# A change to a kernel

A Trainium2 kernel in Tile. Each change is traced through the code before it is run; then its result is given, and at the end why.

## The inputs

From the reference program:

~~~python
kernel_name = 'mk_adaln_ffn_d2_seqx_r8_5d5998'
~~~

The reference program's inputs, by name, type and shape:

~~~text
x: float32 [64, 32, 512]
itok_B_8_3872: int32 [64]
itok_B_2_6: int32 [64]
L0_cond_log_dt: float32 [32]
L0_cond_C: float32 [32, 64, 2]
L0_cond_log_A_real: float32 [32, 64]
L0_cond_A_imag: float32 [32, 64]
L0_cond_D: float32 [32]
L0_ffn_weight: float32 [512, 512]
L0_ffn_lora_A: float32 [8, 512, 16]
L0_ffn_lora_B: float32 [8, 16, 512]
L0_ffn_gw1: float32 [32, 512]
L0_ffn_gb1: float32 [32]
L0_ffn_ln_gamma: float32 [32]
L0_ffn_ln_beta: float32 [32]
L0_ffn_gw2: float32 [8, 32]
L0_ffn_gb2: float32 [8]
L1_cond_W_gate: float32 [1376, 512]
L1_cond_W_up: float32 [1376, 512]
L1_cond_W_down: float32 [512, 1376]
L1_cond_A_gate: float32 [1, 16, 16, 512]
L1_cond_B_gate: float32 [1, 16, 1376, 16]
L1_cond_A_up: float32 [1, 16, 16, 512]
L1_cond_B_up: float32 [1, 16, 1376, 16]
L1_cond_A_down: float32 [1, 16, 16, 1376]
L1_cond_B_down: float32 [1, 16, 512, 16]
L1_ffn_gate_w: float32 [16, 512]
L1_ffn_w_gate_up: float32 [16, 256, 512]
L1_ffn_w_down: float32 [16, 512, 128]
L1_ffn_shared_w_gate_up: float32 [1024, 512]
L1_ffn_shared_w_down: float32 [512, 512]
~~~

## The kernel

This version passes the check below. Parts that the changes do not touch are left out, as marked.

~~~python
from contextlib import ExitStack
import numpy as np
import concourse.bass as bass
import concourse.tile as tile
from concourse import mybir
from concourse._compat import with_exitstack
F32 = mybir.dt.float32
I32 = mybir.dt.int32
AF = mybir.ActivationFunctionType
ALU = mybir.AluOpType
AX = mybir.AxisListType
PSUM = bass.MemoryType.PSUM
DRAM = bass.MemoryType.DRAM
P = 128
B, H, L = 64, 32, 512
NS = 64
TB, NTB = 512, 4
HB = TB // B
NC = L // P
NT = B * H // P
E0, R0, G0 = 8, 16, 32
CAP = int(3.0 * B * H / E0)
F, NF = 1376, 11
E1 = 16
NS1 = 4
NTE = 47
NTU = 42
NA, NB = 16, 32
NQ = NA + NB
KW = 640
SLOT = 1536
GB = 8
NG, TG = B // GB, GB * H
HG = GB // 2
RK = 16
TW = HG * RK // 2
DW = L // 2 + 2 * TW
FP = NF * P
NJ = (NF + 1) // 2
NQ_A = NC + NJ
AW = 2 * RK * NQ_A
TWO_PI_HI = 6.28125
TWO_PI_LO = 2.0 * np.pi - 6.28125
LN2_HI = 0.693145751953125
LN2_LO = np.log(2.0) - 0.693145751953125
MAGIC = 12582912.0
EDGE = 3.1415925
C_ID, C_ONE, C_POS, C_L, C_R = 0, 128, 256, 304, 308
C_SGN, C_B1, C_B2, C_IOTA = 310, 311, 315, 319
C_OWN = 335
C_HALF = 339
NCONST = 355
D_UP, D_COL, D_TOK = 0, 128, 256
NDISP = 272
def _constants():
# ... lines 56 to 58 left out
    c[:, C_ONE : C_ONE + P] = 1.0
    c[:, C_POS : C_POS + NA] = NB * np.arange(NA)
    c[:, C_POS + NA : C_POS + NQ] = np.arange(NB)
    for j in range(NC):
        c[:, C_L + j] = j * P + p
    c[:, C_R] = p % RK
    c[:, C_OWN : C_OWN + HG] = 0.5 * (p[:, None] % HG == np.arange(HG))
    for which in range(2):
        for half in range(2):
            at = C_HALF + (which * 2 + half) * HG
            mine = (p // RK % 2 == which ^ half)[:, None] & (p[:, None] // (2 * RK) == np.arange(HG))
            c[:, at : at + HG] = 0.5 * mine
    c[:, C_SGN] = np.where(p < NS, 1.0, -1.0)
    for at, phase in ((C_B1, p < NS), (C_B2, p >= NS)):
        beta = np.where(phase, np.pi / 2, 0.0)
        c[:, at] = beta
        c[:, at + 1] = beta / (2 * np.pi)
        c[:, at + 2] = -EDGE - beta
        c[:, at + 3] = EDGE - beta
    c[:, C_IOTA : C_IOTA + E1] = E1 - np.arange(E1)
    d = np.zeros((P, NDISP), np.float32)
    d[:, D_UP : D_UP + P] = p[:, None] < p[None, :]
    d[:, D_COL : D_COL + P] = p
    n = np.arange(NT)
    h, b = n % NTB * HB + p[:, None] // 16, n // NTB * 16 + p[:, None] % 16
    d[:, D_TOK : D_TOK + NT] = b // HG * P + h * HG + b % HG
    return c, d
@with_exitstack
def kernel_body(ctx: ExitStack, tc: tile.TileContext, a: dict, out: bass.AP):
    nc = tc.nc
    mm, tt, ts = nc.tensor.matmul, nc.vector.tensor_tensor, nc.vector.tensor_scalar
    stt, red = nc.vector.scalar_tensor_tensor, nc.vector.tensor_reduce
    const = ctx.enter_context(tc.tile_pool(name="const", bufs=1))
    keep = ctx.enter_context(tc.tile_pool(name="keep", bufs=1, side="right"))
    dram = ctx.enter_context(tc.tile_pool(name="dram", bufs=1, space=DRAM))
    ps_mm = ctx.enter_context(tc.tile_pool(name="ps_mm", bufs=2, space=PSUM))
    ps_td = ctx.enter_context(tc.tile_pool(name="ps_td", bufs=2, space=PSUM))
    ps_acc = ctx.enter_context(tc.tile_pool(name="ps_acc", bufs=4, space=PSUM))
    def bank(pool, name):
        return pool.tile([P, TB], F32, tag="bank", name=name)
    def over(x, n):
        return x.unsqueeze(2).to_broadcast([x.shape[0], x.shape[1], n])
    def rows(x, n):
        return x.unsqueeze(1).to_broadcast([x.shape[0], n, x.shape[1]])
    cst = const.tile([P, NCONST], F32, name="cst")
    s4 = const.tile([P, 5, H], F32, name="s4")
    nc.sync.dma_start(s4, a["s4"])
    nc.sync.dma_start(cst, a["cst"])
    dsk = const.tile([1, H], F32, name="dsk")
    nc.gpsimd.dma_start(dsk, a["dskip"])
    ints = const.tile([P, 2, B], I32, name="ints")
    nc.gpsimd.dma_start(ints[:, 0, :], a["length"].partition_broadcast(P))
    nc.gpsimd.dma_start(ints[:, 1, :], a["lora_idx"].partition_broadcast(P))
    row0 = const.tile([P, 3 * G0 + E0], F32, name="row0")
    nc.gpsimd.dma_start(row0, a["row0"].partition_broadcast(P))
    gw2 = const.tile([G0, E0], F32, name="gw2")
    nc.gpsimd.dma_start(gw2, a["gw2"])
    ag = const.tile([P, NC, G0 + P], F32, name="ag")
    nc.gpsimd.dma_start(ag, a["ag"])
    gw = const.tile([P, NC, E1], F32, name="gw")
    nc.gpsimd.dma_start(gw, a["gw"])
    ident = cst[:, C_ID : C_ID + P]
    ones = cst[:, C_ONE : C_ONE + P]
    def col(i):
        return cst[:, i : i + 1]
    def top2(v, oh, best, low, pool):
        t, n = v.shape[1], v.shape[2]
        iota = rows(cst[:, C_IOTA : C_IOTA + n], t)
        at = pool.tile([P, t], F32, tag="top_at", name="top_at")
        cand = pool.tile([P, t, n], F32, tag="top_cand", name="top_cand")
        rest = pool.tile([P, t, n], F32, tag="top_rest", name="top_rest")
        for k in range(2):
            x = v if k == 0 else rest
            red(best[:, k, :], x, AX.X, ALU.max)
            tt(cand, x, over(best[:, k, :], n), ALU.is_equal)
            tt(cand, cand, iota, ALU.mult)
            red(at, cand, AX.X, ALU.max)
            tt(oh[:, k, :, :], cand, over(at, n), ALU.is_equal)
            if k == 0:
                stt(rest, oh[:, 0, :, :], low, v, ALU.mult, ALU.add)
    xall = keep.tile([P, NC, H, B], F32, name="xall")
    xT = [xall[:, :, tb * HB : (tb + 1) * HB, :] for tb in range(NTB)]
    xT = [x.rearrange("p c h b -> p c (h b)") for x in xT]
    nc.sync.dma_start(xT[0], a["xT"][0])
    first = ExitStack()
    wl0 = first.enter_context(tc.tile_pool(name="wl0", bufs=1))
    w0 = wl0.tile([P, NC + 1, L], F32, name="w0")
    nc.sync.dma_start(w0, a["w0"])
    kpad = dram.tile([H, KW], F32, name="kpad")
    intf = const.tile([P, 2, B], F32, name="intf")
    mlen = const.tile([P, NC, B], F32, name="mlen")
    by_hand = {mybir.EngineType.PE, mybir.EngineType.DVE, mybir.EngineType.Activation}
    ordered = ExitStack()
    ordered.enter_context(tc.manual_schedule(engines=by_hand))
    cond = ExitStack()
    wcond = cond.enter_context(tc.tile_pool(name="wcond", bufs=1, side="right"))
    lora = cond.enter_context(tc.tile_pool(name="lora", bufs=2, side="right"))
    wc = wcond.tile([P, NF, 2 * L], F32, name="wc")
    wn = wcond.tile([P, NF, 2, DW], F32, name="wn")
    room = [
        [lora.tile([P, 2 * FP], F32, tag="wb", name="kgen"), 2 * FP],
        [lora.tile([P, 2, NC, P], F32, tag="wr", name="kgen_more", bufs=1).rearrange("p k c t -> p (k c t)"), NC * 2 * P],
    ]
    def small(n=H):
        part = next(r for r in room if r[1] >= n)
        part[1] -= n
        return part[0][:, part[1] : part[1] + n]
    def by_head(n, k):
        return small(n * k).rearrange("p (n k) -> p n k", k=k)
    zero = small(P - 1)[:H]
    nc.gpsimd.memset(zero, 0.0)
    nc.gpsimd.dma_start(kpad[:, 0 : P - 1], zero)
    def exp_parts(x, n):
        k, r, m = small(n), small(n), small(n)
        s = small(n).bitcast(I32)
        ts(k, x, float(np.log2(np.e)), -126.0, ALU.mult, ALU.max)
        ts(k, k, 126.0, MAGIC, ALU.min, ALU.add)
        ts(k, k, MAGIC, None, ALU.subtract)
        stt(r, k, -LN2_HI, x, ALU.mult, ALU.add)
        stt(r, k, -LN2_LO, r, ALU.mult, ALU.add)
        ts(m, r, 1.0 / 5040, None, ALU.mult)
        for c in (1.0 / 720, 1.0 / 120, 1.0 / 24, 1.0 / 6, 0.5, 1.0):
            stt(m, m, c, r, ALU.add, ALU.mult)
        ts(s, k, 127.0, 8388608.0, ALU.add, ALU.mult)
        return m, s.bitcast(F32)
    def reduced(o, theta, k, at):
        if at is None:
            ts(k, theta, 1.0 / (2 * np.pi), MAGIC, ALU.mult, ALU.add)
            ts(k, k, MAGIC, None, ALU.subtract)
        else:
            ts(k, theta, 1.0 / (2 * np.pi), col(at + 1), ALU.mult, ALU.add)
            ts(k, k, MAGIC, MAGIC, ALU.add, ALU.subtract)
        stt(o, k, -TWO_PI_HI, theta, ALU.mult, ALU.add)
        stt(o, k, -TWO_PI_LO, o, ALU.mult, ALU.add)
        if at is None:
            ts(o, o, -EDGE, EDGE, ALU.max, ALU.min)
        else:
            ts(o, o, col(at + 2), col(at + 3), ALU.max, ALU.min)
    def taken(o, at):
        if at is None:
            nc.scalar.activation(o, o, AF.Sin)
        else:
            nc.scalar.activation(o, o, AF.Sin, bias=col(at))
    a_im, c_both = s4[:, 2, :], s4[:, 3:5, :]
    start = small(1)
    nc.vector.memset(start, 0.0)
    nc.scalar.activation(start, start, AF.Exp)
    m, s = exp_parts(s4[:, 0:2, :].rearrange("p c h -> p (c h)"), 2 * H)
    dta = small(2 * H)
    stt(dta, m, 1.0, s, ALU.add, ALU.mult)
    dt, a_re = dta[:, 0:H], dta[:, H : 2 * H]
    im, nre = small(), small()
    tt(im, a_im, dt, ALU.mult)
    stt(nre, a_re, -1.0, dt, ALU.mult, ALU.mult)
    pos = cst[:, C_POS : C_POS + NQ]
    dec, th, kk, sn1 = (by_head(HB, NQ) for _ in range(4))
    kk2, sn2 = by_head(HB, NA), by_head(HB, NA)
    th3, k3, sn3 = (by_head(2, H) for _ in range(3))
    ksb = by_head(HB, NB)
    p_re, q_im = small(), small()
    class Kernels:
        def __init__(self, q):
            self.q, self.hs = q, slice(q * HB, (q + 1) * HB)
        def decays(self):
            tt(dec, over(nre[:, self.hs], NQ), rows(pos, HB), ALU.mult)
            nc.scalar.activation(dec, dec, AF.Exp)
        def angles(self):
            tt(th, over(im[:, self.hs], NQ), rows(pos, HB), ALU.mult)
            reduced(sn1, th, kk, C_B1)
        def more_angles(self):
            reduced(sn2, th[:, :, 0:NA], kk2, C_B2)
        def sines(self):
            taken(sn1, C_B1)
            taken(sn2, C_B2)
        def weighed(self):
            hs = self.hs
            tt(sn1[:, :, NA:NQ], sn1[:, :, NA:NQ], dec[:, :, NA:NQ], ALU.mult)
            self.wk = kk2
            tt(self.wk, sn1[:, :, 0:NA], over(p_re[:, hs], NA), ALU.mult)
            tt(sn2, sn2, over(q_im[:, hs], NA), ALU.mult)
            tt(self.wk, self.wk, sn2, ALU.add)
            tt(self.wk, self.wk, dec[:, :, 0:NA], ALU.mult)
        def products(self):
            self.kp = bank(ps_td, f"kp_{self.q}")
            for i in range(HB):
                mm(self.kp[:NA, i * NB : (i + 1) * NB], self.wk[:, i, :], sn1[:, i, NA:NQ], start=True, stop=True)
        def to_memory(self):
            hs = self.hs
            nc.vector.tensor_copy(ksb[:NA], self.kp[:NA, 0 : HB * NB].rearrange("a (h b) -> a h b", b=NB))
            tt(ksb[0:1, :, 0], ksb[0:1, :, 0], dsk[:, hs], ALU.add)
            to = kpad[hs, P - 1 : P - 1 + L].rearrange("h (a b) -> a h b", b=NB)
            nc.scalar.dma_start(to, ksb[:NA])
        def steps(self):
            return [
                lambda: (self.decays(), self.angles()),
                lambda: (self.more_angles(), self.sines()),
                self.weighed,
                self.products,
                self.to_memory,
            ]
    early = Kernels(0)
    early.decays()
    nc.vector.tensor_copy(th3[:, 0, :], im)
    ts(th3[:, 1, :], im, 0.5, None, ALU.mult)
    reduced(sn3, th3, k3, None)
    taken(sn3, None)
    early.angles()
    early.more_angles()
    early.sines()
    m, s = exp_parts(nre, H)
    e1, t0, t1 = small(), small(), small()
    tt(e1, m, s, ALU.mult)
    stt(e1, s, -1.0, e1, ALU.add, ALU.add)
    cm1, n_re, n_im = small(), small(), small()
    stt(cm1, sn3[:, 1, :], -2.0, sn3[:, 1, :], ALU.mult, ALU.mult)
    stt(n_re, cm1, 1.0, e1, ALU.add, ALU.mult)
    tt(n_re, n_re, cm1, ALU.add)
    stt(n_im, e1, 1.0, sn3[:, 0, :], ALU.add, ALU.mult)
    def product(out, x, re, im, sign=1):
        tt(by_re, x, rows(re, 2), ALU.mult)
        tt(by_im, x, rows(im, 2), ALU.mult)
        parts = by_re[:, 0, :], by_im[:, 1, :]
        tt(out[0], *parts[::sign], ALU.subtract)
        tt(out[1], by_re[:, 1, :], by_im[:, 0, :], ALU.add)
    v, by_re, by_im = (by_head(2, H) for _ in range(3))
    product((v[:, 0, :], v[:, 1, :]), c_both, n_re, n_im)
    rden = small()
    tt(t0, a_re, a_re, ALU.mult)
    tt(t1, a_im, a_im, ALU.mult)
    tt(t0, t0, t1, ALU.add)
    nc.vector.reciprocal(rden, t0)
    ts(rden, rden, 2.0, None, ALU.mult)
    product((t0, t1), v, a_re, a_im, -1)
    stt(p_re, t0, col(C_SGN), rden, ALU.mult, ALU.mult)
    tt(q_im, t1, rden, ALU.mult)
    early.weighed()
    early.products()
    nc.vector.tensor_copy(intf, ints)
    early.to_memory()
    for j in range(NC):
        ts(mlen[:, j, :], intf[:, 0, :], col(C_L + j), None, ALU.is_gt)
    row_a, row_b = const.tile([P, B], I32, name="row_a"), const.tile([P, 2, NG], I32, name="row_b")
    own = const.tile([P, 2, NG], I32, name="own")
    rows_f = const.tile([P, B + 2 * NG], F32, name="rows_f")
    nc.gpsimd.dma_start(own, a["lora_own"])
    def table_rows():
        ts(rows_f[:, 0:B], intf[:, 1, :], float(P), col(C_L), ALU.mult, ALU.add)
        nc.vector.tensor_copy(row_a, rows_f[:, 0:B])
        nc.vector.tensor_copy(rows_f[:, B:], own.rearrange("p k g -> p (k g)"))
        ts(rows_f[:, B:], rows_f[:, B:], float(RK), col(C_R), ALU.mult, ALU.add)
        nc.vector.tensor_copy(row_b.rearrange("p k g -> p (k g)"), rows_f[:, B:])
    def adapters(g):
        wa = lora.tile([P, GB, AW], F32, tag="wa", name=f"wa_{g}", bufs=1)
        for b in range(GB):
            at = bass.IndirectOffsetOnAxis(ap=row_a[:, g * GB + b : g * GB + b + 1], axis=0)
            last = nc.gpsimd.indirect_dma_start(wa[:, b, :], None, a[f"la{b // HG}"], at)
        wb = lora.tile([P, 2 * FP], F32, tag="wb", name=f"wb_{g}")
        wd = lora.tile([P, L], F32, tag="wd", name=f"wd_{g}")
        with tc.issue_after(last.ins):
            for which in range(2):
                at = bass.IndirectOffsetOnAxis(ap=row_b[:, which, g : g + 1], axis=0)
                nc.gpsimd.indirect_dma_start(wb[:, which * FP : (which + 1) * FP], None, a[f"lb{which}"], at)
            at = bass.IndirectOffsetOnAxis(ap=row_b[:, 0, g : g + 1], axis=0)
            nc.gpsimd.indirect_dma_start(wd, None, a["ld"], at)
        return wa.rearrange("p b (i q) -> p b i q", q=NQ_A), wb, wd
    def columns(g, j):
        lo = j // NJ * RK
        src = got[g][0][:, :, lo : lo + RK, NC + j % NJ].rearrange("p (h s b) r -> p s h b r", h=2, s=2)
        for half in range(2):
            at = half * (TW + L // 2)
            to = wn[:, j, :, at : at + TW].rearrange("p s (b r) -> p s b r", r=RK)
            nc.vector.tensor_copy(to, src[:, :, half])
    def gathered_down(g):
        wr = lora.tile([P, 2, NC, P], F32, tag="wr", name=f"wr_{g}", bufs=1)
        for half in range(2):
            src = got[g][0][:, half * HG : (half + 1) * HG, :, 0:NC].rearrange("p b i c -> p c b i")
            nc.scalar.copy(wr[:, half].rearrange("p c (b i) -> p c b i", b=HG), src)
        return wr
    x1d = dram.tile([NTB, P, NC, TB], F32, name="x1d")
    yd = dram.tile([NTE * P, L], F32, name="yd")
    with tc.tile_pool(name="l0", bufs=1) as l0, tc.tile_pool(name="l0b", bufs=2) as l0b:
        hg = l0.tile([P, NT, G0], F32, name="hg")
        none = l0.tile([P, P], F32, name="none")
        nc.gpsimd.memset(none, 0.0)
        for t in range(NTU, NTE):
            rest = yd[t * P : (t + 1) * P, :].rearrange("p (c l) -> p c l", l=P)
            nc.gpsimd.dma_start(rest, rows(none, NC))
        tmp = [l0.tile([P, 4, P], F32, name=f"tmp_{tb}") for tb in range(NTB)]
        mu, var, rstd, nw = (l0.tile([P, NT], F32, name=x) for x in ("mu", "var", "rstd", "nw"))
        gates = l0.tile([P, NT, E0], F32, name="gates_sb")
        oh, best = l0.tile([P, 2, NT, E0], F32, name="oh0"), l0.tile([P, 2, NT], F32, name="best0")
        sg = l0.tile([P, 2, NT], F32, name="sg0")
        cn = bank(ps_acc, "counts")
        def convolved(tb, hl, yT):
            h = tb * HB + hl
            if h % 2 == 0:
                g = l0b.tile([P, 2, L], F32, tag="g", name=f"g_{h}", bufs=3)
# ... lines 356 to 358 left out
                if 4 <= h // 2 < 4 + NF:
                    j = h // 2 - 4
                    with tc.issue_after(load.ins):
                        nc.sync.dma_start(wc[:, j, :], a["cw"][j])
                        nc.sync.dma_start(wn[:, j, :, TW : TW + L // 2], a["cn"][j])
                if hl == HB - 2 and tb + 1 < NTB:
                    with tc.issue_after(load.ins):
                        nc.sync.dma_start(xT[tb + 1], a["xT"][tb + 1])
# ... lines 367 to 393 left out
        def normed(tb):
            ns = slice(tb * 4, tb * 4 + 4)
            h, m, v, r, w = hg[:, ns, :], mu[:, ns], var[:, ns], rstd[:, ns], nw[:, ns]
            sq = l0b.tile([P, 4, G0], F32, tag="sq", name=f"sq_{tb}", bufs=1)
            red(m, h, AX.X, ALU.add)
            ts(m, m, 1.0 / G0, None, ALU.mult)
            tt(h, h, over(m, G0), ALU.subtract)
            tt(sq, h, h, ALU.mult)
            red(v, sq, AX.X, ALU.add)
            ts(v, v, 1.0 / G0, 1e-5, ALU.mult, ALU.add)
            nc.scalar.activation(r, v, AF.Sqrt)
            nc.vector.reciprocal(r, r)
            tt(w, r, r, ALU.mult)
            tt(w, w, v, ALU.mult)
            ts(w, w, -0.5, 1.5, ALU.mult, ALU.add)
            tt(r, r, w, ALU.mult)
            tt(h, h, over(r, G0), ALU.mult)
            tt(h, h, rows(row0[:, G0 : 2 * G0], 4), ALU.mult)
            tt(h, h, rows(row0[:, 2 * G0 : 3 * G0], 4), ALU.add)
            ts(h, h, 0.0, None, ALU.max)
        def turned(tb):
            tr = bank(ps_td, f"hgT_{tb}")
            for i in range(4):
                nc.tensor.transpose(tr[:G0, i * P : (i + 1) * P], hg[:, tb * 4 + i, :], ident)
            hT = l0b.tile([P, TB], F32, tag="tw", name=f"hT_{tb}")
            nc.scalar.copy(hT[:G0], tr[:G0, :])
            return hT
        def gated(tb, hT):
            gp = bank(ps_td, f"gates_{tb}")
            for i in range(4):
                mm(gp[:, i * E0 : (i + 1) * E0], hT[:G0, i * P : (i + 1) * P], gw2, start=True, stop=True)
            return gp
        def chosen(tb, gp):
            ns = slice(tb * 4, tb * 4 + 4)
            to = gates[:, ns, :]
            tt(to, gp[:, 0 : 4 * E0].rearrange("p (n e) -> p n e", e=E0), rows(row0[:, 3 * G0 :], 4), ALU.add)
            top2(to, oh[:, :, ns, :], best[:, :, ns], -1e30, l0)
        def counted(tb):
            for n in range(tb * 4, tb * 4 + 4):
                mm(cn[:, 0 : 2 * E0], ones, oh[:, :, n, :], start=(n == 0), stop=(n == NT - 1))
        def main(yT, ps, o, cs=range(NC)):
            for c in cs:
                mm(
                    ps,
                    w0[:, c, o * P : (o + 1) * P],
                    yT[:, c, :],
                    start=(c == 0),
                    stop=(c == NC - 1),
                )
        def added(tb, o, ps):
            tt(xT[tb][:, o, :], xT[tb][:, o, :], ps, ALU.add)
        toeplitz = []
        for tb in range(NTB):
            yT = l0b.tile([P, NC, TB], F32, tag="yT", name=f"yT_{tb}")
            steps = Kernels(tb + 1).steps() if tb + 1 < NTB else []
            for hl in range(HB):
                convolved(tb, hl, yT)
                if hl < len(steps):
                    steps[hl]()
                if hl == 1 and tb > 0:
                    counted(tb - 1)
                j = (tb - 2) * HB + hl
                if 0 <= j < NF:
                    columns(0, j)
# ... lines 458 to 470 left out
            if tb == NTB - 1:
                nc.scalar.activation(l0.tile([P, 1], F32, name="one_exp"), col(C_SGN), AF.Exp)
# ... lines 473 to 475 left out
            if tb < NTB - 1:
# ... lines 477 to 481 left out
                added(tb, 3, ps[3])
        tt(sg[:, 1, :], best[:, 1, :], best[:, 0, :], ALU.subtract)
        nc.scalar.activation(sg[:, 1, :], sg[:, 1, :], AF.Exp)
        added(NTB - 1, 0, ps[0])
        counted(NTB - 1)
        ps.append(bank(ps_acc, f"main_{NTB - 1}_3"))
        main(yT, ps[3], 3)
        ts(sg[:, 0, :], sg[:, 1, :], 1.0, None, ALU.add)
        nc.vector.reciprocal(sg[:, 0, :], sg[:, 0, :])
        tt(sg[:, 1, :], sg[:, 1, :], sg[:, 0, :], ALU.mult)
        for k in range(2):
            tt(oh[:, k, :, :], oh[:, k, :, :], over(sg[:, k, :], E0), ALU.mult)
        allowed = l0.tile([P, 2, E0], F32, name="allowed")
        ts(
            allowed,
            cn[:, 0 : 2 * E0].rearrange("p (k e) -> p k e", e=E0),
            float(CAP),
            1.0 / R0,
            ALU.is_le,
            ALU.mult,
        )
        for k in range(2):
            tt(oh[:, k, :, :], oh[:, k, :, :], rows(allowed[:, k, :], NT), ALU.mult)
        wgt = l0.tile([P, NT * E0], F32, name="wgt")
        tt(wgt, oh[:, 0, :, :].rearrange("p n e -> p (n e)"), oh[:, 1, :, :].rearrange("p n e -> p (n e)"), ALU.add)
        def weighed(tb):
            flat = tmp[tb].rearrange("p i (e r) -> p (i e) r", r=R0)
            tt(flat, flat, over(wgt[:, tb * 4 * E0 : (tb + 1) * 4 * E0], R0), ALU.mult)
        def across(tb):
            tr = bank(ps_td, f"tmpT_{tb}")
            for i in range(4):
                nc.tensor.transpose(tr[:, i * P : (i + 1) * P], tmp[tb][:, i, :], ident)
            tw = l0b.tile([P, TB], F32, tag="tw", name=f"tw_{tb}")
            nc.scalar.copy(tw, tr)
            return tw
        def raised(tb, tw):
            for o in range(NC):
                up = bank(ps_acc, f"lora_{tb}_{o}")
                mm(up, w0[:, NC, o * P : (o + 1) * P], tw, start=True, stop=True)
                added(tb, o, up)
            nc.gpsimd.dma_start(x1d[tb], xT[tb])
# ... lines 523 to 534 left out
    zd = dram.tile([NT * P, L], F32, name="zd")
    wshared = ctx.enter_context(tc.tile_pool(name="wshared", bufs=1))
    sw = [wshared.tile([P, SLOT], F32, name=f"sw_{j}") for j in range(NS1)]
    for j in range(NS1):
        nc.sync.dma_start(sw[j], a["sw"][j])
    glu = ctx.enter_context(tc.tile_pool(name="glu", bufs=2))
    rt = ctx.enter_context(tc.tile_pool(name="rt", bufs=1))
    disp = rt.tile([P, NDISP], F32, name="disp")
    nc.gpsimd.dma_start(disp, a["disp"])
    lg = rt.tile([P, NT, E1], F32, name="lg")
    oh = rt.tile([P, 2, NT, E1], F32, name="oh")
    best, shr = rt.tile([P, 2, NT], F32, name="best"), rt.tile([P, 2, NT], F32, name="shr")
    mx, sm = rt.tile([P, NT], F32, name="mx"), rt.tile([P, NT], F32, name="sm")
    both = rt.tile([P, NT, E1], F32, name="both")
    posi = rt.tile([P, 2, NT], I32, name="posi")
    tok = rt.tile([P, NTE + 1], I32, name="tok")
    of_tile = rt.tile([1, NTE + 1], I32, name="of_tile")
    zT = xT
    NE = NT * E1
    def logits(q):
        lp = bank(ps_td, f"lp_{q}")
        for c in range(NC):
            mine = xall[:, c, :, q * 16 : (q + 1) * 16]
            mm(lp[:E1, :], gw[:, c, :], mine, start=(c == 0), stop=(c == NC - 1))
        lt = glu.tile([P, TB], F32, tag="si", name=f"lt_{q}")[:E1, :]
        nc.scalar.copy(lt, lp[:E1, :])
        return lt
    def by_tokens(q, lt):
        lp = bank(ps_td, f"lpt_{q}")
        for n in range(NTB):
            nc.tensor.transpose(lp[:, n * E1 : (n + 1) * E1], lt[:, n * P : (n + 1) * P], ident[:E1, :E1])
        to = lg[:, q * NTB : (q + 1) * NTB, :]
        nc.vector.tensor_copy(to, lp[:, 0 : NTB * E1].rearrange("p (n e) -> p n e", e=E1))
    def chosen(q):
        ns = slice(q * NTB, (q + 1) * NTB)
        x, o, b = lg[:, ns, :], oh[:, :, ns, :], best[:, :, ns]
        red(mx[:, ns], x, AX.X, ALU.max)
        tt(x, x, over(mx[:, ns], E1), ALU.subtract)
        nc.scalar.activation(x, x, AF.Exp)
        red(sm[:, ns], x, AX.X, ALU.add)
        nc.vector.reciprocal(sm[:, ns], sm[:, ns])
        tt(x, x, over(sm[:, ns], E1), ALU.mult)
        top2(x, o, b, -2.0, rt)
        tt(sm[:, ns], b[:, 0, :], b[:, 1, :], ALU.add)
        nc.vector.reciprocal(sm[:, ns], sm[:, ns])
        tt(shr[:, :, ns], b, rows(sm[:, ns], 2), ALU.mult)
        tt(both[:, ns, :], o[:, 0, :, :], o[:, 1, :, :], ALU.add)
    def gate_up(ps, tb, j, which, cs=range(NC), bs=slice(0, B)):
        to = ps.rearrange("p (h b) -> p h b", b=B)[:, :, bs]
        for c in cs:
            i = which * L + c * P
            mine = xall[:, c, tb * HB : (tb + 1) * HB, bs]
            mm(to, sw[j][:, i : i + P], mine, start=(c == 0), stop=(c == NC - 1))
    l1s = ExitStack()
    l1 = l1s.enter_context(tc.tile_pool(name="l1c", bufs=2))
    rdm = [l1.tile([P, GB * RK], F32, name=f"rdm_{half}", bufs=1) for half in range(2)]
    for half in range(2):
        nc.vector.memset(rdm[half], 0.0)
    def batches(g, c, half=None):
        lo, n = (g * GB, GB) if half is None else (g * GB + half * HG, HG)
        return xall[:, c, :, lo : lo + n]
    def ranks(g, wr):
# ... lines 597 to 606 left out
        r = l1.tile([P, 2, TG], F32, tag="r", name=f"rs_{g}")
# ... lines 608 to 616 left out
    def features(half):
        return slice(TW, DW - TW) if half == 0 else slice(0, L // 2)
    class Group:
        def __init__(self, g):
            self.g = g
            self.zp = [[bank(ps_acc, f"zp_{g}_{half}_{s}") for s in range(2)] for half in range(2)]
        def down(self, j, at):
            for half in range(2):
                lo = half * TW
                for s in range(2):
                    mm(
                        self.zp[half][s][:, 0 : DW - TW],
                        at[:, half, :],
                        wn[:, j, s, lo : lo + DW - TW],
                        start=(j == 0),
                        stop=(j == NF - 1),
                    )
        def own(self):
            for half in range(2):
                at = half * L // 2
                for s in range(2):
                    own = cst[:, C_OWN + 2 * s : C_OWN + 2 * s + 2]
                    tt(
                        rdm[half].rearrange("p (b k r) -> p k b r", k=2, r=RK)[:, half, 2 * s : 2 * s + 2],
                        self.zp[half][s][:, at : at + TW].rearrange("p (b r) -> p b r", r=RK),
                        over(own, RK),
                        ALU.mult,
                    )
            self.zt = [l1.tile([P, L], F32, tag="zt", name=f"zt_{self.g}_{half}", bufs=3) for half in range(2)]
            for half in range(2):
                for s in range(2):
                    copy = (nc.scalar.copy, nc.vector.tensor_copy)[s]
                    copy(self.zt[half][:, s * L // 2 : (s + 1) * L // 2], self.zp[half][s][:, features(half)])
        def turn_own(self):
            ps = bank(ps_td, f"rdt_{self.g}")
            for half in range(2):
                nc.tensor.transpose(ps[:, half * P : (half + 1) * P], rdm[half], ident)
            self.rd = l1.tile([P, 2 * P], F32, tag="rd", name=f"rd_{self.g}")
            nc.scalar.copy(self.rd, ps[:, 0 : 2 * P])
        def adapt(self):
            for half in range(2):
                zl = bank(ps_td, f"zl_{self.g}_{half}")
                mm(zl, self.rd[:, half * P : (half + 1) * P], got[self.g][2], start=True, stop=True)
                zt = self.zt[half]
                tt(zt, zt, zl, ALU.add)
                n = self.g * 2 + half
                nc.sync.dma_start(zd[n * P : (n + 1) * P, :], zt)
        def turn(self):
            for half in range(2):
                ps = bank(ps_td, f"ztp_{self.g}_{half}")
                for c in range(NC):
                    nc.tensor.transpose(ps[:, c * P : (c + 1) * P], self.zt[half][:, c * P : (c + 1) * P], ident)
                lo = self.g * GB + half * HG
                copy = (nc.vector.tensor_copy, nc.scalar.copy)[half]
                copy(xall[:, :, :, lo : lo + HG], ps.rearrange("p (c h b) -> p c h b", c=NC, b=HG))
    r = ranks(0, wr)
    past = None
    for g in range(NG):
        wa, wb, wd = got[g]
        this = Group(g)
        before = None
        for j in range(NF):
            ps = bank(ps_mm, f"gu_{g}_{j}")
            for which in range(2):
                half = ps[:, which * TG : (which + 1) * TG]
                for c in range(NC):
                    i = which * L + c * P
                    mm(half, wc[:, j, i : i + P], batches(g, c), start=(c == 0), stop=False)
                if which == 0 and j == 0 and past is not None:
                    past.turn_own()
                i = which * FP + j * P
                mm(half, wb[:, i : i + P], r[:, which, :], start=False, stop=True)
            si = glu.tile([P, TB], F32, tag="si", name=f"si_{g}_{j}")[:, 0:TG]
            nc.scalar.activation(si, ps[:, 0:TG], AF.Silu)
            at = glu.tile([P, TB], F32, tag="at", name=f"at_{g}_{j}")[:, 0:TG]
# ... lines 692 to 697 left out
            )
            if past is not None:
                if j == 0:
                    past.adapt()
# ... lines 702 to 706 left out
            if j == 2 and g + 1 < NG:
                got.append(adapters(g + 1))
            if before is not None:
                this.down(j - 1, before)
            before = at
# ... lines 712 to 730 left out
    def shared(tb, behind=None, midway=None, hooks=None, first=None):
        op = []
        hooks = hooks or {}
        def done(*step):
            if step in hooks:
                hooks[step]()
        def down(j, at):
            if j == 0:
                op.extend(bank(ps_acc, f"op_{tb}_{o}") for o in range(NC))
            for o in range(NC):
                i = 2 * L + o * P
                mm(op[o], sw[j][:, i : i + P], at, start=(j == 0), stop=(j == NS1 - 1))
            done("down", j)
        before = None
        for j in range(NS1):
            if j == 0 and first is not None:
                pair = first()
            else:
                banks = ps_mm if hooks else (ps_mm, ps_td)[j % 2]
                pair = []
                for which in range(2):
# ... lines 752 to 756 left out
            si = glu.tile([P, TB], F32, tag="si", name=f"ssi_{tb}_{j}")
            nc.scalar.activation(si, pair[0], AF.Silu)
            at = glu.tile([P, TB], F32, tag="at", name=f"sat_{tb}_{j}")
            product = tt(at, si, pair[1], ALU.mult)
            if j == 0:
                x1 = pools[tb // 2].tile([P, NC, TB], F32, tag="acc", name=f"x1_{tb}")
                nc.sync.dma_start(x1, x1d[tb])
                acc.append(x1)
            done("up", j)
            if behind is not None:
                with tc.issue_after(product.ins):
                    behind(j)
            if before is not None:
                down(j - 1, before)
            before = at
            if j == 1 and midway is not None:
                midway()
        down(NS1 - 1, before)
        for o in range(NC):
            tt(x1[:, o, :], x1[:, o, :], op[o], ALU.add)
    def begun():
# ... lines 778 to 787 left out
        wbig = wide.enter_context(tc.tile_pool(name="wbig", bufs=1, side="right"))
        wall.append(wbig.tile([P, E1, SLOT], F32, name="wall"))
# ... lines 790 to 794 left out
        pools.append(ctx.enter_context(tc.tile_pool(name="early", bufs=2)))
# ... lines 796 to 801 left out
    def summed(x, n, step):
        pad, s, k = n // 2 * step, 1, 0
        while s < n:
            d = s * step
            tt(x[:, 1 - k, pad:], x[:, k, pad:], x[:, k, pad - d : pad + n * step - d], ALU.add)
            s, k = 2 * s, 1 - k
        return x[:, k, pad:]
    class Places:
        def __init__(self):
            rw = routing.enter_context(tc.tile_pool(name="rtw", bufs=1))
            self.rb = routing.enter_context(tc.tile_pool(name="rtb", bufs=2))
            self.cum = rw.tile([P, 2, NE // 2 + NE], F32, name="cum")
            self.tot, self.place = rw.tile([P, NE], F32, name="tot"), rw.tile([P, NT, E1], F32, name="place")
            self.cut = rw.tile([P, 2, E1 // 2 + E1], F32, name="cut")
            self.ntl, self.base = rw.tile([P, E1], F32, name="ntl"), rw.tile([P, E1], F32, name="base")
            self.pos, self.til, self.off = (rw.tile([P, 2, NT], F32, name=x) for x in ("pos", "til", "off"))
            self.owner = rw.tile([1, NTE + 1], F32, name="owner")
            nc.vector.memset(self.cum[:, :, 0 : NE // 2], 0.0)
            nc.vector.memset(self.cut[:, :, 0 : E1 // 2], 0.0)
            self.made = []
        def counts(self):
# ... lines 823 to 826 left out
            cum, cut, ntl, base, place = self.cum, self.cut, self.ntl, self.base, self.place
            nc.vector.tensor_copy(self.tot, total[:, 0:NE])
            nc.vector.tensor_copy(cum[:, 0, NE // 2 :], total[:, 0:NE])
            upto = summed(cum, NT, E1)
            ts(ntl, upto[:, NE - E1 :], 1.0 / P, (P - 1.0) / P - 0.5 + 0.5 / P, ALU.mult, ALU.add)
            ts(ntl, ntl, MAGIC, MAGIC, ALU.add, ALU.subtract)
            nc.vector.tensor_copy(cut[:, 0, E1 // 2 :], ntl)
            self.ends = summed(cut, E1, 1)
            tt(base, self.ends, ntl, ALU.subtract)
            ts(base, base, float(P), None, ALU.mult)
            pf = place.rearrange("p n e -> p (n e)")
            tt(pf, upto, self.tot, ALU.subtract)
            tt(pf, pf, ahead[:, 0:NE], ALU.add)
            tt(place, place, rows(base, NT), ALU.add)
        def positions(self):
            pos, til, off, place = self.pos, self.til, self.off, self.place
            for k in range(2):
                tt(oh[:, k, :, :], oh[:, k, :, :], place, ALU.mult)
                red(pos[:, k, :], oh[:, k, :, :], AX.X, ALU.add)
            nc.vector.tensor_copy(posi, pos)
            ts(til, pos, 1.0 / P, -0.5 + 0.5 / P, ALU.mult, ALU.add)
            ts(til, til, MAGIC, MAGIC, ALU.add, ALU.subtract)
            stt(off, til, -float(P), pos, ALU.mult, ALU.add)
        def owners(self):
            past = self.cum[0:1].rearrange("p k n -> p (k n)").rearrange("p (t e) -> p t e", e=E1)
            at = disp[0:1, D_COL : D_COL + NTE + 1]
            tt(past, over(at, E1), rows(self.ends[0:1, :], NTE + 1), ALU.is_ge)
            red(self.owner, past, AX.X, ALU.add)
            ts(self.owner, self.owner, E1 - 1.0, None, ALU.min)
            nc.vector.tensor_copy(of_tile, self.owner)
            nc.vector.tensor_copy(of_tile[:, NTE : NTE + 1], self.ends[0:1, E1 - 1 : E1])
        def one_hot(self, i):
            k, ns = i % 2, slice(i // 2 * 4, i // 2 * 4 + 4)
            at_row = self.rb.tile([P, 4, P], F32, tag="at_row", name=f"at_row_{i}")
            at = disp[:, D_COL : D_COL + P]
            tt(at_row, rows(at, 4), over(self.off[:, k, ns], P), ALU.is_equal)
            in_tile = self.rb.tile([P, 4, NTE + 1], F32, tag="in_tile", name=f"in_tile_{i}")
            tt(in_tile, rows(at[:, 0 : NTE + 1], 4), over(self.til[:, k, ns], NTE + 1), ALU.is_equal)
            ids = disp[:, D_TOK + i // 2 * 4 : D_TOK + i // 2 * 4 + 4]
            tt(in_tile, in_tile, over(ids, NTE + 1), ALU.mult)
            self.made.append((at_row, in_tile))
        def listed(self, i):
# ... lines 869 to 879 left out
            if i == NQ_L - 1:
                nc.vector.tensor_copy(tok, self.held[:, 0 : NTE + 1])
    NQ_L = 2 * NT // 4
    def begin_places():
        chosen(NG // 2 - 1)
        places.append(Places())
    def listing(i):
        def both_engines():
            if i < NQ_L:
                places[0].one_hot(i)
            if i > 0:
                places[0].listed(i - 1)
        return both_engines
    def wflat():
        return wall[0].rearrange("p e s -> p (e s)")
    def gathered(t):
        zr = pool_of[0].tile([P, L], F32, tag="zr", name=f"zr_{t}", bufs=3)
        nc.gpsimd.indirect_dma_start(
            zr, None, zd[:, :], bass.IndirectOffsetOnAxis(ap=tok[:, t : t + 1], axis=0)
        )
        return zr
    def turned(t, zr):
        ps = bank(ps_td, f"zrp_{t}")
        for c in range(NC):
            nc.tensor.transpose(ps[:, c * P : (c + 1) * P], zr[:, c * P : (c + 1) * P], ident)
        x = pool_of[0].tile([P, NC, P], F32, tag="zx" if mm_of[0] is ps_mm else "zr", name=f"zx_{t}", bufs=2 if mm_of[0] is ps_mm else 3)
        nc.scalar.copy(x.rearrange("p c t -> p (c t)"), ps)
        return x
    def weights_of(t):
        return nc.tensor.snap(nc.tensor.value_load(of_tile[0:1, t : t + 1], min_val=0, max_val=E1 - 1) * SLOT)
    def gated(t, x, start):
        ps = bank(mm_of[0], f"egu_{t}")
        for c in range(NC):
            mm(ps[:, 0:256], x[:, c, :], wflat()[:, bass.ds(start + c * 256, 256)], start=(c == 0), stop=(c == NC - 1))
        si = pool_of[0].tile([P, P], F32, tag="esi", name=f"esi_{t}")
        nc.scalar.activation(si, ps[:, 0:P], AF.Silu)
        at = pool_of[0].tile([P, P], F32, tag="eat", name=f"eat_{t}")
        tt(at, si, ps[:, P : 2 * P], ALU.mult)
        return at
    def flipped(t, at):
        ps = bank(acc_of[0], f"eap_{t}")
        nc.tensor.transpose(ps[:, 0:P], at, ident)
        x = pool_of[0].tile([P, P], F32, tag="eax", name=f"eax_{t}")
        nc.vector.tensor_copy(x, ps[:, 0:P])
        return x
    def lowered(t, start, x):
        ps = bank(acc_of[0], f"ey_{t}")
        mm(ps, x, wflat()[:, bass.ds(start + 1024, L)], start=True, stop=True)
        y = pool_of[0].tile([P, L], F32, tag="ey", name=f"eys_{t}")
        nc.vector.tensor_copy(y, ps)
        nc.sync.dma_start(yd[t * P : (t + 1) * P, :], y)
    def worked(lo, hi, x=None):
        x = turned(lo, gathered(lo)) if x is None else x
        late, start, later = None, weights_of(lo), None
        for t in range(lo, hi):
            at = gated(t, x, start)
            if t + 1 < hi:
                later = weights_of(t + 1)
                x = turned(t + 1, gathered(t + 1))
            if late is not None:
                lowered(*late)
            late = (t, start, flipped(t, at))
# ... lines 942 to 944 left out
    def more():
        routing.close()
        pool_of.append(experts.enter_context(tc.tile_pool(name="ex", bufs=2)))
        ahead.append(turned(0, gathered(0)))
        used = nc.values_load(of_tile[0:1, NTE : NTE + 1], min_val=0, max_val=NTE)
        acc_of[0] = mm_of[0] = ps_td
        with tc.If(used > NTU):
            worked(NTU, NTE)
        acc_of[0], mm_of[0] = ps_acc, ps_mm
    hooks = {
        ("up", 0): begin_places,
        ("down", 0): lambda: places[0].counts(),
        ("up", 2): lambda: (places[0].positions(), places[0].owners()),
        ("up", 3): listing(0),
    }
# ... lines 960 to 966 left out
    pools.append(ctx.enter_context(tc.tile_pool(name="late_acc", bufs=2, side="right")))
    with tc.tile_pool(name="fin", bufs=NT) as fin:
        order = [q * NTB + tb for tb in range(NTB) for q in range(NTB)]
        pairs = []
        for n in order:
            g = [fin.tile([P, L], F32, tag=f"g{k}", name=f"g{k}_{n}", bufs=(NT, 4)[k]) for k in range(2)]
# ... lines 973 to 977 left out
        def weighed(lo, hi):
            for i in range(lo, hi):
                n, g = order[i], pairs[i]
                ts(g[0], g[0], shr[:, 0, n : n + 1], None, ALU.mult)
                stt(g[0], g[1], shr[:, 1, n : n + 1], g[0], ALU.mult, ALU.add)
        cuts = (0, 0, 4, 7, 10, 13, NT)
        shared(2, behind=lambda j: weighed(cuts[j], cuts[j + 1]))
        def routed():
            for tb in range(NTB):
                for o in range(NC):
                    ps = bank((ps_mm, ps_td)[o % 2], f"moe_{tb}_{o}")
                    by_head = ps.rearrange("p (h b) -> p h b", b=B)
                    for q in range(4):
                        src = pairs[tb * 4 + q][0][:, o * P : (o + 1) * P]
                        nc.tensor.transpose(by_head[:, :, q * 2 * GB : (q + 1) * 2 * GB], src, ident)
                    tt(acc[tb][:, o, :], acc[tb][:, o, :], ps, ALU.add)
                    if tb < NTB - 1:
                        nc.sync.dma_start(out[tb, :, o, :], acc[tb][:, o, :])
        shared(3, behind=lambda j: weighed(cuts[4 + j], cuts[5 + j]) if j < 2 else None, midway=routed)
        for o in range(NC):
            nc.sync.dma_start(out[3, :, o, :], acc[3][:, o, :])
def _layout(v):
    n = {k: np.asarray(x) for k, x in v.items()}
    def chunks(w, reverse=False):
        w = w.reshape(NC, P, -1)
        return (w[:, ::-1] if reverse else w).transpose(1, 0, 2)
    def reversed_cols(w):
        return w.reshape(w.shape[0], -1, P)[:, :, ::-1].reshape(w.shape)
    a = dict(zip(("cst", "disp"), _constants(), strict=True))
    x = n["x"].reshape(B, NTB, HB, NC, P)[..., ::-1]
    a["xT"] = x.transpose(1, 4, 3, 2, 0).reshape(NTB, P, NC, TB)
    parts = [np.broadcast_to(n["L0_cond_log_dt"][None, :], (NS, H)), n["L0_cond_log_A_real"].T]
    parts += [n["L0_cond_A_imag"].T, n["L0_cond_C"][..., 0].T, n["L0_cond_C"][..., 1].T]
    s4 = np.stack(parts, 1)
    a["s4"] = np.concatenate([s4, s4], 0)
    a["dskip"] = n["L0_cond_D"][None, :]
    a["length"], a["lora_idx"] = n["itok_B_8_3872"], n["itok_B_2_6"]
# ... lines 1015 to 1020 left out
    a["ag"] = chunks(np.concatenate([n["L0_ffn_gw1"].T, la], 1))
    w0 = chunks(reversed_cols(n["L0_ffn_weight"].T))
    lb = reversed_cols(n["L0_ffn_lora_B"].reshape(E0 * R0, L))
    a["w0"] = np.concatenate([w0, lb[:, None]], 1)
    def padded(w):
        return np.concatenate([w, np.zeros((NF * P - F, w.shape[1]), w.dtype)]).reshape(NF, P, -1)
# ... lines 1027 to 1032 left out
    def by_row(w, nk):
        return w.reshape(E1, RK, nk, P).transpose(0, 3, 1, 2)
# ... lines 1035 to 1044 left out
    def whole(gu, dn):
        return gu.reshape(2, P, NC, P), reversed_cols(dn.T)
# ... lines 1047 to 1060 left out
def kernel(**inputs):
    import concourse.bacc as bacc
    from concourse.bass_utils import run_bass_kernel_spmd
    nc = bacc.Bacc("TRN2", target_bir_lowering=False, num_devices=1)
    arrays, aps = {}, {}
    for name, x in _layout(inputs).items():
        arrays[f"in_{name}"] = x
        aps[name] = nc.dram_tensor(f"in_{name}", x.shape, mybir.dt.from_np(x.dtype), kind="ExternalInput").ap()
    out = nc.dram_tensor("out", (NTB, P, NC, TB), F32, kind="ExternalOutput").ap()
# ... lines 1070 to 1075 left out
~~~

## The check

Each version is built for the chip and then run in the instruction-level simulator with its race detector on. The run must end, and the outputs must be finite and agree with the reference within bounds. A version can fail by a data race, a semaphore race, a deadlock, NaN or inf, wrong values, a read of memory that it has not written, or a refusal by the build. The simulator fills memory that was never written with NaN and refuses most reads of bytes that still belong to an earlier tile. Tile gives a tile its slot at its first write; tiles of one tag take their slots in the order in which the code first writes them, while other ready work may be reordered; a deadlock over slots is found when the kernel is built.

## Change 1, to the kernel above

~~~diff
--- before.py
+++ after.py
@@ -168,44 +168,47 @@
     zero = small(P - 1)[:H]
     nc.gpsimd.memset(zero, 0.0)
     nc.gpsimd.dma_start(kpad[:, 0 : P - 1], zero)
+    def run(*streams):
+        streams = list(streams)
+        while streams:
+            streams = [x for x in streams if next(x, None) is not None]
     def exp_parts(x, n):
         k, r, m = small(n), small(n), small(n)
         s = small(n).bitcast(I32)
-        ts(k, x, float(np.log2(np.e)), -126.0, ALU.mult, ALU.max)
-        ts(k, k, 126.0, MAGIC, ALU.min, ALU.add)
-        ts(k, k, MAGIC, None, ALU.subtract)
-        stt(r, k, -LN2_HI, x, ALU.mult, ALU.add)
-        stt(r, k, -LN2_LO, r, ALU.mult, ALU.add)
-        ts(m, r, 1.0 / 5040, None, ALU.mult)
+        yield ts(k, x, float(np.log2(np.e)), -126.0, ALU.mult, ALU.max)
+        yield ts(k, k, 126.0, MAGIC, ALU.min, ALU.add)
+        yield ts(k, k, MAGIC, None, ALU.subtract)
+        yield stt(r, k, -LN2_HI, x, ALU.mult, ALU.add)
+        yield stt(r, k, -LN2_LO, r, ALU.mult, ALU.add)
+        yield ts(m, r, 1.0 / 5040, None, ALU.mult)
         for c in (1.0 / 720, 1.0 / 120, 1.0 / 24, 1.0 / 6, 0.5, 1.0):
-            stt(m, m, c, r, ALU.add, ALU.mult)
-        ts(s, k, 127.0, 8388608.0, ALU.add, ALU.mult)
+            yield stt(m, m, c, r, ALU.add, ALU.mult)
+        yield ts(s, k, 127.0, 8388608.0, ALU.add, ALU.mult)
         return m, s.bitcast(F32)
-    def reduced(o, theta, k, at):
+    def sine(o, theta, k, at):
         if at is None:
-            ts(k, theta, 1.0 / (2 * np.pi), MAGIC, ALU.mult, ALU.add)
-            ts(k, k, MAGIC, None, ALU.subtract)
+            yield ts(k, theta, 1.0 / (2 * np.pi), MAGIC, ALU.mult, ALU.add)
+            yield ts(k, k, MAGIC, None, ALU.subtract)
         else:
-            ts(k, theta, 1.0 / (2 * np.pi), col(at + 1), ALU.mult, ALU.add)
-            ts(k, k, MAGIC, MAGIC, ALU.add, ALU.subtract)
-        stt(o, k, -TWO_PI_HI, theta, ALU.mult, ALU.add)
-        stt(o, k, -TWO_PI_LO, o, ALU.mult, ALU.add)
+            yield ts(k, theta, 1.0 / (2 * np.pi), col(at + 1), ALU.mult, ALU.add)
+            yield ts(k, k, MAGIC, MAGIC, ALU.add, ALU.subtract)
+        yield stt(o, k, -TWO_PI_HI, theta, ALU.mult, ALU.add)
+        yield stt(o, k, -TWO_PI_LO, o, ALU.mult, ALU.add)
         if at is None:
-            ts(o, o, -EDGE, EDGE, ALU.max, ALU.min)
-        else:
-            ts(o, o, col(at + 2), col(at + 3), ALU.max, ALU.min)
-    def taken(o, at):
-        if at is None:
+            yield ts(o, o, -EDGE, EDGE, ALU.max, ALU.min)
             nc.scalar.activation(o, o, AF.Sin)
         else:
+            yield ts(o, o, col(at + 2), col(at + 3), ALU.max, ALU.min)
             nc.scalar.activation(o, o, AF.Sin, bias=col(at))
     a_im, c_both = s4[:, 2, :], s4[:, 3:5, :]
     start = small(1)
     nc.vector.memset(start, 0.0)
     nc.scalar.activation(start, start, AF.Exp)
-    m, s = exp_parts(s4[:, 0:2, :].rearrange("p c h -> p (c h)"), 2 * H)
     dta = small(2 * H)
-    stt(dta, m, 1.0, s, ALU.add, ALU.mult)
+    def exponential(x):
+        m, s = yield from exp_parts(x, 2 * H)
+        yield stt(dta, m, 1.0, s, ALU.add, ALU.mult)
+    run(exponential(s4[:, 0:2, :].rearrange("p c h -> p (c h)")))
     dt, a_re = dta[:, 0:H], dta[:, H : 2 * H]
     im, nre = small(), small()
     tt(im, a_im, dt, ALU.mult)
@@ -223,13 +226,10 @@
             tt(dec, over(nre[:, self.hs], NQ), rows(pos, HB), ALU.mult)
             nc.scalar.activation(dec, dec, AF.Exp)
         def angles(self):
-            tt(th, over(im[:, self.hs], NQ), rows(pos, HB), ALU.mult)
-            reduced(sn1, th, kk, C_B1)
+            yield tt(th, over(im[:, self.hs], NQ), rows(pos, HB), ALU.mult)
+            yield from sine(sn1, th, kk, C_B1)
         def more_angles(self):
-            reduced(sn2, th[:, :, 0:NA], kk2, C_B2)
-        def sines(self):
-            taken(sn1, C_B1)
-            taken(sn2, C_B2)
+            yield from sine(sn2, th[:, :, 0:NA], kk2, C_B2)
         def weighed(self):
             hs = self.hs
             tt(sn1[:, :, NA:NQ], sn1[:, :, NA:NQ], dec[:, :, NA:NQ], ALU.mult)
@@ -250,47 +250,47 @@
             nc.scalar.dma_start(to, ksb[:NA])
         def steps(self):
             return [
-                lambda: (self.decays(), self.angles()),
-                lambda: (self.more_angles(), self.sines()),
+                lambda: (self.decays(), run(self.angles())),
+                lambda: run(self.more_angles()),
                 self.weighed,
                 self.products,
                 self.to_memory,
             ]
     early = Kernels(0)
-    early.decays()
-    nc.vector.tensor_copy(th3[:, 0, :], im)
-    ts(th3[:, 1, :], im, 0.5, None, ALU.mult)
-    reduced(sn3, th3, k3, None)
-    taken(sn3, None)
-    early.angles()
-    early.more_angles()
-    early.sines()
-    m, s = exp_parts(nre, H)
-    e1, t0, t1 = small(), small(), small()
-    tt(e1, m, s, ALU.mult)
-    stt(e1, s, -1.0, e1, ALU.add, ALU.add)
-    cm1, n_re, n_im = small(), small(), small()
-    stt(cm1, sn3[:, 1, :], -2.0, sn3[:, 1, :], ALU.mult, ALU.mult)
-    stt(n_re, cm1, 1.0, e1, ALU.add, ALU.mult)
-    tt(n_re, n_re, cm1, ALU.add)
-    stt(n_im, e1, 1.0, sn3[:, 0, :], ALU.add, ALU.mult)
+    rden, t0, t1 = small(), small(), small()
+    def angles():
+        yield nc.vector.tensor_copy(th3[:, 0, :], im)
+        yield ts(th3[:, 1, :], im, 0.5, None, ALU.mult)
+        yield from sine(sn3, th3, k3, None)
+        yield early.decays()
+        yield from early.angles()
+        yield from early.more_angles()
+        yield tt(t0, a_re, a_re, ALU.mult)
+        yield tt(t1, a_im, a_im, ALU.mult)
+        yield tt(t0, t0, t1, ALU.add)
+        yield nc.vector.reciprocal(rden, t0)
+        yield ts(rden, rden, 2.0, None, ALU.mult)
     def product(out, x, re, im, sign=1):
-        tt(by_re, x, rows(re, 2), ALU.mult)
-        tt(by_im, x, rows(im, 2), ALU.mult)
+        yield tt(by_re, x, rows(re, 2), ALU.mult)
+        yield tt(by_im, x, rows(im, 2), ALU.mult)
         parts = by_re[:, 0, :], by_im[:, 1, :]
-        tt(out[0], *parts[::sign], ALU.subtract)
-        tt(out[1], by_re[:, 1, :], by_im[:, 0, :], ALU.add)
+        yield tt(out[0], *parts[::sign], ALU.subtract)
+        yield tt(out[1], by_re[:, 1, :], by_im[:, 0, :], ALU.add)
     v, by_re, by_im = (by_head(2, H) for _ in range(3))
-    product((v[:, 0, :], v[:, 1, :]), c_both, n_re, n_im)
-    rden = small()
-    tt(t0, a_re, a_re, ALU.mult)
-    tt(t1, a_im, a_im, ALU.mult)
-    tt(t0, t0, t1, ALU.add)
-    nc.vector.reciprocal(rden, t0)
-    ts(rden, rden, 2.0, None, ALU.mult)
-    product((t0, t1), v, a_re, a_im, -1)
-    stt(p_re, t0, col(C_SGN), rden, ALU.mult, ALU.mult)
-    tt(q_im, t1, rden, ALU.mult)
+    def coefficients():
+        m, s = yield from exp_parts(nre, H)
+        e1, cm1, n_re, n_im, w0, w1 = (small() for _ in range(6))
+        yield tt(e1, m, s, ALU.mult)
+        yield stt(e1, s, -1.0, e1, ALU.add, ALU.add)
+        yield stt(cm1, sn3[:, 1, :], -2.0, sn3[:, 1, :], ALU.mult, ALU.mult)
+        yield stt(n_re, cm1, 1.0, e1, ALU.add, ALU.mult)
+        yield stt(n_im, e1, 1.0, sn3[:, 0, :], ALU.add, ALU.mult)
+        yield tt(n_re, n_re, cm1, ALU.add)
+        yield from product((v[:, 0, :], v[:, 1, :]), c_both, n_re, n_im)
+        yield from product((w0, w1), v, a_re, a_im, -1)
+        yield stt(p_re, w0, col(C_SGN), rden, ALU.mult, ALU.mult)
+        yield tt(q_im, w1, rden, ALU.mult)
+    run(angles(), coefficients())
     early.weighed()
     early.products()
     nc.vector.tensor_copy(intf, ints)
~~~

### Trace

1. The diff, hunk by hunk.
 - Hunk 1 adds `run(*streams)`, which advances generators in turn. It makes `exp_parts` a generator and merges `reduced` and `taken` into the generator `sine`. It wraps the first exponential in `exponential(x)`. The bytes are `small` slices of `kgen` and `kgen_more`, `dta` among them.
 - Hunk 2 makes `Kernels.angles` and `more_angles` generators and removes `sines`. Buffers: `th`, `kk`, `kk2`, `sn1`, `sn2`.
 - Hunk 3 alters `steps`. It replaces the straight early sequence by two streams, `angles()` and `coefficients()`, and allocates `rden, t0, t1` early. New slices `w0, w1` take the second product. No semaphore, PSUM tag or pool is altered.

2. How `run` decides. The line is `streams = [x for x in streams if next(x, None) is not None]`. A stream stays only if the value it yields is not None. An exhausted generator gives the default None and is removed. A live generator that yields None gives the same value and is also removed, with the rest of its body never executed. So every `yield` operand must be a non-None value. Do the builders return one? The later line `product = tt(at, si, pair[1], ALU.mult)` followed by `product.ins` shows that `tt` returns an object. `ts` and `stt` are bound the same way from `nc.vector`; their returned values are not shown used in the printed code, so they are taken here to behave like `tt`.

3. The first `run`. `exponential` delegates with `yield from exp_parts(x, 2 * H)`. Inside are six yields, then six from the `for c` loop, then the yield that writes `s`: 13 in all. The `return m, s.bitcast(F32)` reaches `m, s`, and the fourteenth yield writes `dta`. The fifteenth `next` exhausts it. Instruction order matches the old code, and `dt, a_re` are taken from `dta` after that. This place closes with the final `stt(dta, m, 1.0, s, ...)` being emitted before `im` and `nre` use it.

4. Does `small` still have room? The first part has 2 * 1408 = 2816 elements. Use in order: 127 + 1 for `zero` and `start`, 256 for the first `exp_parts`, 64 for `dta`, 64 for `im, nre`, 4 * 8 * 48 = 1536, 2 * 128 = 256, 192 for `th3, k3, sn3`, 256 for `ksb`, 64 for `p_re, q_im`. The sum is 2816 exactly. The second part holds 4 * 2 * 128 = 1024. It now takes 96 for `rden, t0, t1`, 192 for `v, by_re, by_im`, 128 for `exp_parts(nre, H)` and 6 * 32 = 192, a total of 608. `next(r for r in room if r[1] >= n)` always finds a part, so space is fine.

5. Names. In `coefficients`, `w0, w1` are local to that function, so the weight tile `w0` outside is not rebound. `product` is called only from `coefficients`, after `v, by_re, by_im` are bound, because a generator body runs only when advanced. `angles()` in the outer scope and the method `early.angles()` are distinct. No name is missing.

6. The second `run`, trip by trip, `run(angles(), coefficients())`.
 - Trip 1: `angles` yields the `tensor_copy` into `th3[:, 0, :]`; `coefficients` yields the first `ts` on `k`.
 - Trip 2: `ts(th3[:, 1, :], ...)` beside the second `ts` on `k`.
 - Trips 3 to 7: with `at is None`, `sine(sn3, th3, k3, None)` yields five times: two `ts`, two `stt`, and the clamping `ts`.
 - Trip 8: `angles` resumes, emits `nc.scalar.activation(o, o, AF.Sin)`, leaves `sine`, and reaches `yield early.decays()`.
 (If `tensor_copy` returned None, the stream would end even sooner, at trip 1; the finding below would only grow.)

7. What does `early.decays()` give? Its body is `tt(dec, over(nre[:, self.hs], NQ), rows(pos, HB), ALU.mult)` and `nc.scalar.activation(dec, dec, AF.Exp)`, with no `return`. Python therefore gives None. Both instructions are emitted, then the generator yields None, `next` returns None, and the filter removes `angles()` at trip 8.

 Everything after that yield is skipped: `yield from early.angles()`, `yield from early.more_angles()`, the two products and the sum in `t0, t1`, `nc.vector.reciprocal(rden, t0)`, and `ts(rden, rden, 2.0, ...)`. Nothing else resumes that generator, since the list that held it is replaced. None of these instructions exists in the built program.

8. Who then reads those bytes? `coefficients` continues alone. Its 13 yields of `exp_parts` end at trip 13. It then writes `e1`, reads `sn3` (written in trips 5 to 8, so present), forms `n_re`, `n_im`, and runs both products into `v` and `w0, w1`. All of these have writers. Then comes `stt(p_re, w0, col(C_SGN), rden, ALU.mult, ALU.mult)`. Does any earlier line write `rden`? It is a fresh slice from `small()`, whose cursor only decreases, so no other slice overlaps it. Its only writers were the skipped `reciprocal` and `ts`. `rden` is read without ever having been written. `q_im` reads it as well.

9. The next reader, `early.weighed()`, begins with `tt(sn1[:, :, NA:NQ], sn1[:, :, NA:NQ], dec[:, :, NA:NQ], ALU.mult)`. `sn1` should come from `sine(sn1, th, kk, C_B1)`, which was skipped for kernel 0. `sn2` likewise is read by `tt(sn2, sn2, over(q_im[:, hs], NA), ALU.mult)`. Both are unwritten slices of `kgen`. Later kernels refill `sn1` and `sn2` through `steps`, but `p_re` and `q_im` are computed once and feed every kernel.

10. The remaining place, `steps`. `lambda: (self.decays(), run(self.angles()))` calls `decays` outside any yield, so its None does no harm there. `run(self.more_angles())` yields only `ts` and `stt` values, and the Sin activations come after the last yield but before exhaustion, so they are emitted. `angles` of a later kernel rewrites `th` before `more_angles` reads it. This part keeps its meaning. Lines of `convolved` are left out and do not decide this.

11. Weighing. The loss of the stream's tail happens when the Python is traced, so it is the same on every schedule. The build need not stop: `kgen_more` as a tile has writers in other slices. At run time the first bad access is the read of `rden` (or of the unwritten `sn1`, `sn2` soon after) in memory that nothing has filled. That memory carries the simulator's NaN, so a NaN report (E) is the neighbouring way this could be named; the cause is a read of never-written bytes. Forecast: failure by an uninitialised read.

Verdict before the run: it reads memory that it has not written, or goes out of bounds (chance of passing: 3 in 100).

### Result

The version read memory that it had not written, or went out of bounds.

~~~text
RuntimeError: Attempt to read data for sbuf tensor kgen_more_110 (id: 21) accessed memory that's uninitialized
~~~

## Trying a fix

Step 7 found it, and step 8 the read. `kgen_more_110` is the tile of `small` slices holding `rden`; its only writers fell after `yield early.decays()`. A repair of `run` must tell exhaustion from a yielded None. Mending `run` covers every `yield`, including those whose builder's return is unshown, such as `reciprocal`.

~~~diff
--- before.py
+++ after.py
@@ -170,7 +170,7 @@
     nc.gpsimd.dma_start(kpad[:, 0 : P - 1], zero)
     def run(*streams):
-        streams = list(streams)
+        streams, ended = list(streams), object()
         while streams:
-            streams = [x for x in streams if next(x, None) is not None]
+            streams = [x for x in streams if next(x, ended) is not ended]
     def exp_parts(x, n):
         k, r, m = small(n), small(n), small(n)
~~~

Only an exhausted generator now gives `ended`, so `angles()` survives trip 8. It writes `sn1` and `sn2`, then finishes `rden` at trip 24, before `p_re` reads it at trip 28; `sn3` is complete at trip 8, before `cm1` at trip 16. Slice use stays at 2816 and 608 elements. The remaining risk is a second fault hidden until now, in the new engine order or in left-out lines. It looks small. Chance of passing: 93 in 100.

The patched version passed the check.

The run confirms that the whole of `angles()` is now built. The patch cures the fault: no order is added, and the interleaving of the two streams stays. Its only hunk was tested alone. What `reciprocal` returns stays unshown, and no longer matters. No other printed loop tests a generator against None. The patched version was not run on a chip.

## Why change 1 failed

The rule comes from the code: `next(x, None)` returns None both for an exhausted generator and for one that yields None, so a filter on None cannot tell them apart. `decays` has no `return`.

Before the change `early.decays()` was a plain statement in straight-line code, where nothing tested its value.

A chip would be harmed as well (not run): `p_re` and `q_im` would be formed from leftover SBUF bytes and feed every kernel.

The trace in hindsight. Steps 2, 7 and 8 decided it and hold: the filter, the None from `early.decays()`, and the reader left without a writer. Step 4's exact 2816 places `rden` in the second part.

One detail of step 4 is false: the new code takes `dta` before the first `exp_parts`, not after it, which leaves the sum unchanged.

Step 2 rested on a guess that `ts` and `stt` return non-None values. The message settles it, and step 6's doubt about `tensor_copy`. Had any of them given None, an unwritten slice of `kgen` (`dta` or `sn3`) would have been read earlier.

To carry over. When straight-line emission becomes generators driven by a loop that tests for None, check what every `yield` hands over: a yielded None, such as that of a helper without a `return`, ends its stream silently, and any instructions after it are never built.
